# A change to a kernel

A Trainium2 kernel in raw Bass. Each change is traced through the code before it is run; then its result is given, and at the end why.

## The inputs

From the reference program:

~~~python
kernel_name = 'mk_metaformer_d1_conv_nchw128_r2_2fcd9e'
~~~

The reference program's inputs, by name, type and shape:

~~~text
x: float32 [4, 64, 32, 32]
L0_conv_offset_w: float32 [18, 64, 3, 3]
L0_conv_offset_b: float32 [18]
L0_conv_mask_w: float32 [9, 64, 3, 3]
L0_conv_mask_b: float32 [9]
L0_conv_weight: float32 [64, 64, 3, 3]
L0_conv_bn_gamma: float32 [64]
L0_conv_bn_beta: float32 [64]
L0_conv_bn_mean: float32 [64]
L0_conv_bn_var: float32 [64]
L0_ffn_sigma: float32 [16]
L0_ffn_phi: float32 [2048, 16]
L0_ffn_M_u: float32 [4, 3, 64, 64]
L0_ffn_M_phi_plus: float32 [4, 16, 64, 64]
L0_ffn_M_phi_minus: float32 [4, 16, 64, 64]
L0_ffn_log_weights: float32 [4]
L0_ffn_gumbel: float32 [4]
~~~

## The kernel

This version passes the check below. Parts that the changes do not touch are left out, as marked.

~~~python
import numpy as np
import concourse.bass as bass
from concourse import mybir
from contextlib import ExitStack
F32, F16, I32 = mybir.dt.float32, mybir.dt.float16, mybir.dt.int32
ALU, ACT, AX = mybir.AluOpType, mybir.ActivationFunctionType, mybir.AxisListType
P = 128
B, C, H, W = 4, 64, 32, 32
T = H * W
BP = B // 2
NJ = T // (2 * P)
NQ = BP * NJ
NR = 2 * NQ
BLK = 4
TAPS = 9
NOFF = 3 * TAPS
# ... lines 17 to 22 stand in the diff
BRANCHES = 4
HLEN = HALF + 2
HPAD = P + 2
HROW = HPAD + HALF + 2
START = 2
LN1_EPS, LN2_EPS, BN_EPS = 1e-6, 1e-5, 1e-5
# ... lines 29 to 32 left out
TAP_HALVES = (range(0, 5), range(5, 9))
# ... lines 34 to 36 left out
def metaformer_kernel(nc, x, offset_w, offset_b, mask_w, mask_b, weight, gamma, beta, mean, var,
                      sigma, phi, m_u, m_plus, m_minus, log_weights, gumbel, ident_in, grid_in, first_row_in, out):
    ctx = ExitStack()
    with ctx:
        def sb(name, shape, dt=F32):
            return ctx.enter_context(nc.sbuf_tensor(name, shape, dt))
        def sem(name):
            return ctx.enter_context(nc.semaphore(name))
        def dram(name, shape, dt=F32):
# ... lines 46 to 60 stand in the diff
        w_scaled = sb("w_scaled", [C, TAPS * C])
        w_main = sb("w_main", [P, 5, C])
        bn_col = sb("bn_col", [C, 2])
        bn_row = sb("bn_row", [P, 4, C])
        x_tok = sb("x_tok", [P, NQ, 2, 2, C])
        stat = sb("stat", [P, 6, 16])
        offs = sb("offs", [P, NQ, BLK, NOFF])
        mask = sb("mask", [P, NQ, BLK, TAPS])
        pos = sb("pos", [P, BLK, TAPS, 2])
        pos_i = sb("pos_i", [P, BLK, TAPS, 2], I32)
        corner = sb("corner", [P, BLK, TAPS, 2])
        frac = sb("frac", [P, BLK, TAPS, 2])
        anti = sb("anti", [P, BLK, TAPS, 2])
        my = sb("my", [P, 2, BLK, TAPS])
        idx_f = sb("idx_f", [P, BLK, TAPS])
        idx = sb("idx", [P, 2, BLK, TAPS], I32)
        G = sb("G", [P, BLK, TAPS, ROW])
        V = sb("V", [P, 2, TAPS * C])
        vT = sb("vT", [P, 2, 5, P])
# ... lines 80 to 94 left out
        mu_raw = sb("mu_raw", [C, BRANCHES, 3 * C])
# ... lines 96 to 99 left out
        filt = sb("filt", [P, K * 2 * HLEN])
        filt_h = filt[:].bitcast(F16).rearrange("s (k p h c) -> s k p h c", k=K, p=2, h=2)
        mixw = sb("mixw", [P, 4, 2, K * C])
        mixw_flat = mixw[:].rearrange("c s p k -> c (s p k)")
# ... lines 104 to 106 left out
        n_pad = n_pad_flat.rearrange("c (b y x) -> c b y x", b=BP, y=PH)
        off_ch = filt[:, late + 6408:late + 7432].rearrange("n (b s) -> n b s", b=2)
        w_raw = filt[0:C, late + 7432:late + 8008]
        x_ch = mixw_flat[:, 0:BP * T].rearrange("c (b t) -> c b t", b=BP)
# ... lines 111 to 126 stand in the diff
        s_x = [sem(f"s_x{i}") for i in range(BP)]
# ... lines 128 to 135 stand in the diff
        woff_ready, woff_turned, woff_copied = sem("woff_ready"), sem("woff_turned"), sem("woff_copied")
        w_ready, w_turned, w_copied = sem("w_ready"), sem("w_turned"), sem("w_copied")
        phi_turned, f_rows_ready, f_rows_stored = sem("phi_turned"), sem("f_rows_ready"), sem("f_rows_stored")
        diag_ready, f_scale_ready, f_scale_done = sem("diag_ready"), sem("f_scale_ready"), sem("f_scale_done")
        w_diag_ready, mats_summed, mu_summed = sem("w_diag_ready"), sem("mats_summed"), sem("mu_summed")
        mats_ready, mu_ready, uT_zeroed = sem("mats_ready"), sem("mu_ready"), sem("uT_zeroed")
        off_done, off_laid, off_turned, off_copied, mask_exp = (
            sem(n) for n in ("off_done", "off_laid", "off_turned", "off_copied", "mask_exp"))
        br_ready, br_exp = sem("br_ready"), sem("br_exp")
        idx_ready = sem("idx_ready")
        gathered = [sem(f"gathered{i}") for i in range(BLK)]
        v_ready = [sem(f"v_ready{i}") for i in range(2)]
        val_copied, y_done, y_exp, y_used, u_ready = (
            sem(n) for n in ("val_copied", "y_done", "y_exp", "y_used", "u_ready"))
        val_turned, y_convolved, y_copied = sem("val_turned"), sem("y_convolved"), sem("y_copied")
        u_turned, u_copied = sem("u_turned"), sem("u_copied")
        filt_loaded = [sem(f"filt_loaded{k}") for k in range(K)]
        conv_done = [sem(f"conv_done{i}") for i in range(2)]
        conv_copied = [sem(f"conv_copied{i}") for i in range(2)]
        pass_mixed, mixed_copied, pass_turned = sem("pass_mixed"), sem("mixed_copied"), sem("pass_turned")
        out_copied, out_stored = sem("out_copied"), [sem(f"out_stored{i}") for i in range(2)]
        dve_step = sem("dve_step")
        pool_marks, pe_marks, dve_marks, act_marks = (sem(f"{n}_marks") for n in ("pool", "pe", "dve", "act"))
# ... lines 159 to 174 stand in the diff
            sp.dma_start(first_row[:], first_row_in).then_inc(s_const, 16)
            sp.dma_start(off_bias[:, 0:2 * TAPS], ap(offset_b, 0, [[0, P], [1, 2 * TAPS]])).then_inc(s_const, 16)
# ... lines 177 to 220 stand in the diff
        def _(pool):
# ... lines 222 to 237 stand in the diff
        def _(dve):
            steps = [0]
            def link(ins):
                steps[0] += 1
                ins.then_inc(dve_step, 1)
                dve.wait_ge(dve_step, steps[0])
            def rsqrt(y, v, t):
                link(dve.tensor_scalar(t.bitcast(I32), v.bitcast(I32), 1, None, ALU.logical_shift_right))
                link(dve.tensor_scalar(y.bitcast(I32), t.bitcast(I32), -1.0, RSQRT_SEED, ALU.mult, ALU.add))
                for _ in range(3):
                    link(dve.scalar_tensor_tensor(t, y, -0.5, y, ALU.mult, ALU.mult))
                    link(dve.tensor_tensor(t, t, v, ALU.mult))
                    link(dve.scalar_tensor_tensor(y, t, 1.5, y, ALU.add, ALU.mult))
            for s in (*v_ready, y_used):
# ... lines 252 to 317 stand in the diff
                link(dve.tensor_tensor(br[:, 2, :], br[:, 0, :], br[:, 1, :], ALU.add))
                link(dve.tensor_reduce(br[:, 3, 0:1], br[:, 2, :], AX.X, ALU.max))
                dve.tensor_scalar(br[:, 4, :], br[:, 2, :], br[:, 3, 0:1], None, ALU.subtract).then_inc(br_ready, 1)
                for r in range(BRANCHES):
                    dve.memset(br[:, 8, r:r + 1], float(BRANCHES - r))
            def branch_weights():
# ... lines 324 to 348 left out
            def main_weights():
                dve.wait_ge(s_bn, 16 * 6)
                bn = bn_row[C:C + 1]
                tmp = expo[C:C + 1]
                link(dve.tensor_scalar(bn[:, 3, :], bn[:, 3, :], BN_EPS, None, ALU.add))
                rsqrt(tmp[:, 0, :], bn[:, 3, :], tmp[:, 1, :])
                link(dve.tensor_tensor(bn[:, 0, :], bn[:, 0, :], tmp[:, 0, :], ALU.mult))
                link(dve.tensor_tensor(bn[:, 2, :], bn[:, 2, :], bn[:, 0, :], ALU.mult))
                dve.tensor_tensor(w_main[C:C + 1, 4, :], bn[:, 1, :], bn[:, 2, :], ALU.subtract).then_inc(w_ready, 1)
                dve.wait_ge(s_w, 16)
                link(dve.tensor_scalar(bn_col[:, 1:2], bn_col[:, 1:2], BN_EPS, None, ALU.add))
                rsqrt(st2[0:C, 0, 0:1], bn_col[:, 1:2], st2[0:C, 1, 0:1])
                link(dve.tensor_tensor(bn_col[:, 0:1], bn_col[:, 0:1], st2[0:C, 0, 0:1], ALU.mult))
                dve.tensor_scalar(w_scaled[:].rearrange("o (t c) -> o t c", t=TAPS),
                                  w_raw.rearrange("o (c t) -> o t c", t=TAPS), bn_col[:, 0:1], None, ALU.mult
                                  ).then_inc(w_ready, 1)
# ... lines 365 to 379 left out
            def weigh(q, p, b2):
                k = 2 * p + b2
                dve.wait_ge(gathered[k], 16 * TAPS * (q + 1))
                g = G[:, k].rearrange("s t (n c) -> s (t n) c", c=C)
                w = wts[:, q % 2, k].rearrange("s t n -> s (t n)").unsqueeze(2).broadcast_to([P, 4 * TAPS, C])
                link(dve.tensor_tensor(g, g, w, ALU.mult))
                link(dve.tensor_tensor(G[:, k, :, 0:2 * C], G[:, k, :, 0:2 * C], G[:, k, :, 2 * C:4 * C], ALU.add))
                if b2 == 0:
                    dve.wait_ge(val_turned, START + 2 * q + p)
                dve.tensor_tensor(V[:, b2].rearrange("s (t c) -> s t c", c=C), G[:, k, :, 0:C], G[:, k, :, C:2 * C], ALU.add
                                  ).then_inc(v_ready[b2], 1)
# ... lines 391 to 399 left out
            def normalise(q, p):
# ... lines 401 to 411 left out
                dve.wait_ge(u_turned, START + r)
                link(dve.tensor_tensor(u, cen[:],
                                       st2[:, 4, :].unsqueeze(2).broadcast_to([P, 2, C]), ALU.mult))
                link(dve.tensor_scalar(hi, u, U_SCALE, None, ALU.mult))
                dve.scalar_tensor_tensor(lo, u, U_SCALE, hi, ALU.mult, ALU.subtract).then_inc(u_ready, 1)
# ... lines 417 to 455 stand in the diff
                if q + 1 < NQ:
                    weigh(q + 1, 0, 0)
                finish(q, 1)
                if q + 1 < NQ:
                    weigh(q + 1, 0, 1)
        @block.scalar
        def _(act):
            for i, v in enumerate((sigma, log_weights, gumbel)):
                dst = sig[:, 0, :] if i == 0 else br[:, i - 1, :]
                act.dma_start(dst, ap(v, 0, [[0, P], [1, K if i == 0 else BRANCHES]])).then_inc(s_small, 16)
            act.dma_start(w_raw, ap(weight, 0, [[C * TAPS, C], [1, C * TAPS]])).then_inc(s_w, 16)
            for i, v in enumerate((gamma, var)):
                act.dma_start(bn_col[:, i:i + 1], ap(v, 0, [[1, C], [1, 1]])).then_inc(s_bn, 16)
            for i, v in enumerate((gamma, beta, mean, var)):
                act.dma_start(bn_row[C:C + 1, i, :], ap(v, 0, [[C, 1], [1, C]])).then_inc(s_bn, 16)
            for s in (u_copied, *conv_copied):
# ... lines 472 to 521 stand in the diff
            def copy_values(r):
                act.wait_ge(val_turned, START + r + 1)
                for b2 in range(2):
                    act.copy(vT[:, b2, 0:4, :], val_ps[b2][:].rearrange("k (m s) -> k m s", m=4))
                act.copy(vT[0:C, :, 4, :], tail_ps[0:C, 0:256].rearrange("k (b s) -> k b s", b=2)).then_inc(val_copied, 1)
            def copy_convolved(r):
                act.wait_ge(y_convolved, r + 1)
                act.copy(y_chan[:], y_chan_ps).then_inc(y_copied, 1)
            def exp_y(r):
                act.wait_ge(y_done, r + 1)
                act.wait_ge(y_used, START + r)
                act.activation(expo[:], y_ps.rearrange("s (b c) -> s b c", b=2), ACT.Exp, scale=-1.0).then_inc(y_exp, 1)
            def copy_tokens(r):
                q, p = divmod(r, 2)
                act.wait_ge(u_turned, START + r + 1)
                act.copy(uT[:, p, q // NJ, 1 + P * (q % NJ):1 + P * (q % NJ) + P],
                         tok_ps[(q + p) % 2]).then_inc(u_copied, 1)
            copy_values(0)
# ... lines 540 to 550 stand in the diff
                    act.wait_ge(conv_done[b2], K * n + k + 1)
                    act.activation(u_conv[:, k % 2, b2], conv_ps[b2][:, 0:2 * P].rearrange("c (p a) -> c p a", p=2), ACT.Copy,
                                   scale=f_scale[:, k:k + 1]).then_inc(conv_copied[b2], 1)
# ... lines 554 to 562 left out
            for n in range(NQ):
# ... lines 564 to 582 left out
                act.copy(mixed[:], acc_ps[n % 2][:, 0:2 * P].rearrange("e (b a) -> e b a", b=2)).then_inc(mixed_copied, 1)
            store_pass(NQ - 1)
            for stored in out_stored:
                act.wait_ge(stored, 16 * NQ // 2)
        @block.tensor
        def _(pe):
# ... lines 589 to 603 stand in the diff
                                    ident[0:NOFF, 0:NOFF])
            last.then_inc(woff_turned, 1)
            pe.wait_ge(s_phi, 16)
            for par in range(2):
                for j in range(NJ):
                    last = pe.transpose(val_ps[par][0:K, P * j:P * j + P], phi_sb[:, j, par, :], ident)
            last.then_inc(phi_turned, 1)
# ... lines 611 to 668 stand in the diff
                        rows = slice(C * kh, C * kh + C)
                        b = 2 * p + kh
                        if r:
# ... lines 672 to 674 left out
                        pe.matmul(bank[b][:], w_diag[rows, r, 1 + p, :], m_raw[rows, r, 1],
                                  start=False, stop=(r == BRANCHES - 1), skip_group_check=True).then_inc(mats_summed, 1)
                if r:
# ... lines 678 to 686 stand in the diff
                rows = min(P, (TAPS - 2 * m) * C)
# ... lines 688 to 693 stand in the diff
                    pe.wait_ge(v_ready[b2], START + r + 1)
                pe.wait_ge(y_used, START + r)
                for b2 in range(2):
                    for m in range(4):
                        pe.transpose(val_ps[b2][:, P * m:P * m + P], V[:, b2, P * m:P * m + P], ident)
                    last = pe.transpose(tail_ps[0:C, P * b2:P * b2 + P], V[:, b2, 4 * P:4 * P + C], ident)
                last.then_inc(val_turned, 1)
            def convolve_values(r):
                pe.wait_ge(val_copied, r + 1)
                pe.sem_inc(pe_marks, 1)
                for m in range(5):
                    rows = min(P, (TAPS - 2 * m) * C + 1)
                    for b2 in range(2):
                        last = pe.matmul(y_chan_ps[C * b2:C * b2 + C, :], w_main[0:rows, m, :], vT[0:rows, b2, m, :],
                                         start=(m == 0), stop=(m == 4))
                last.then_inc(y_convolved, 1)
            def turn_convolved(r):
                pe.wait_ge(y_copied, r + 1)
                pe.transpose(y_ps, y_chan[:], ident).then_inc(y_done, 1)
            def turn_tokens(r):
                pe.wait_ge(u_ready, r + 1)
                pe.wait_ge(u_copied, START + r)
# ... lines 716 to 728 stand in the diff
                    half = slice(C * p, C * p + C)
                    for b2 in range(2):
                        last = pe.matmul(acc_ps[n % 2][C * b2:C * b2 + C, 2 * P + P * p:3 * P + P * p], ident[:, half],
                                         mixed[:, b2, :], start=False, stop=False, skip_group_check=True)
                last.then_inc(pass_turned, 1)
            for n in range(NQ):
# ... lines 735 to 768 left out
                def add_lags():
# ... lines 770 to 772 left out
                    for lag in range(3):
                        (src, shift), (src1, shift1) = [((p - lag) % 2, (p - lag) // 2) for p in range(2)]
                        for s, a0, a1 in ranges:
                            for b2 in range(2):
                                half = slice(C * b2, C * b2 + C)
                                u = uT[half, src, bp, 1 + P * j + shift + a0:1 + P * j + shift + a1]
                                u = bass.AP(u.tensor, u.offset, [u.ap[0], [(src1 - src) * BP * (1 + HALF) + shift1 - shift, 2], u.ap[-1]])
                                pe.matmul(acc[half, 2 * P:4 * P].rearrange("e (p a) -> e p a", p=2)[:, :, a0:a1], mu[half, s, lag, :], u,
                                          start=False, stop=False, skip_group_check=True)
                pe.wait_ge(u_ready, 2 * n + 1)
                pe.matmul(acc[:, 2 * P:3 * P], x_tok[:, n, 0].rearrange("s b c -> s (b c)"), swap,
                          start=True, stop=False, skip_group_check=True)
                for k in range(K):
                    convolve(k)
                    if k == ODD_TOKENS_AT:
                        turn_tokens(2 * n + 1)
# ... lines 789 to 814 left out
def constants():
    s = P - 1 - np.arange(P)
    grid = np.zeros((P, 2 * NJ, NOFF), np.float32)
    for j in range(NJ):
        for p in range(2):
# ... lines 820 to 826 stand in the diff
    import concourse.bacc as _bacc
    from concourse import mybir as _mybir
    from concourse.bass_utils import run_bass_kernel_spmd as _run
# ... lines 830 to 839 left out
~~~

## The check

Each version is built for the chip and then run in the instruction-level simulator with its race detector on. The run must end, and the outputs must be finite and agree with the reference within bounds. A version can fail by a data race, a semaphore race, a deadlock, NaN or inf, wrong values, a read of memory that it has not written, or a refusal by the build. The simulator fills memory that was never written with NaN and refuses most reads of bytes that still belong to an earlier tile.

## Change 1, to the kernel above

~~~diff
--- before.py
+++ after.py
@@ -17,6 +17,7 @@
 NCH = 32
 ROW = 4 * C
 SIDE = H + 1
+IMAGE = SIDE * W + 1
 PH, PW = H + 2, W + 2
 K = 16
 HALF = T // 2
@@ -46,15 +47,15 @@
             return nc.dram_tensor(name, shape, dt, kind="Internal").ap()
         def ap(a, offset, dims):
             return bass.AP(a.tensor, offset, dims)
-        padded = dram("padded", [B, PH, PW, C])
-        table = [dram(f"corner_table{i}", [2 * SIDE * SIDE, ROW]) for i in range(BP)]
+        table = [dram(f"corner_table{i}", [2 * IMAGE + 1, 2 * C]) for i in range(BP)]
+        corners = [t for t in table]
         hankel = dram("filter_rows", [K, 4, HROW], F16)
         ident_swap = sb("ident_swap", [P, 3, P])
         ident, swap = ident_swap[:, 0, :], ident_swap[:, 1, :]
         fold = ident_swap[:, 2, 0:C]
         grid = sb("grid", [P, 8, NOFF])
         first_row = sb("first_row", [P, BLK])
-        zeros = sb("zeros", [P, PW * C // 16])
+        zeros = sb("zeros", [C, 2 * C])
         ones = sb("ones", [K, P])
         off_bias = sb("off_bias", [P, NOFF])
         w_off = sb("w_off", [P, TAPS, NCH])
@@ -111,16 +112,17 @@
         x_rev = mixw_flat[:, BP * T:2 * BP * T].rearrange("c (b t) -> c b t", b=BP)
         w_off_dup = mixw_flat[0:NOFF, 4096:5248].rearrange("o (t h c) -> o t h c", t=TAPS, h=2)
         w_off_raw = mixw_flat[0:NOFF, 5248:5824]
-        f_rows = mixw_flat[0:K, 5824:5824 + 2 * HROW].bitcast(F16).rearrange("k (p h c) -> k p h c", p=2, h=2)
-        phi_sb = mixw_flat[:, 7112:7240].rearrange("s (j p k) -> s j p k", j=NJ, p=2)
+        centred, squared = filt[:, 0:16 * C], filt[:, 16 * C:32 * C]
+        f_rows = filt[0:K, 2048:2048 + 2 * HROW].bitcast(F16).rearrange("k (p h c) -> k p h c", p=2, h=2)
+        phi_sb = filt[:, 3400:3528].rearrange("s (j p k) -> s j p k", j=NJ, p=2)
         n_uT = sb("n_uT", [P, 2 * BP * (1 + HALF)])
         n_tok = n_uT[:, 0:NQ * 4 * C].rearrange("s (q b p c) -> s q b p c", q=NQ, b=2, p=2)
         uT = n_uT[:].rearrange("c (p b a) -> c p b a", p=2, b=BP)
         bank = [ctx.enter_context(nc.psum_tensor(f"bank{i}", [P, 512], F32)) for i in range(8)]
         conv_ps, acc_ps = bank[0:2], bank[2:4]
         val_ps, tail_ps = bank[4:6], bank[6]
-        off_bank = (bank[7], bank[4])
-        scale_ps = bank[5]
+        off_bank = ((bank[7], bank[3]), (bank[2], bank[3]))
+        scale_ps = bank[2]
         wts = bank[7][:, 0:2 * BLK * TAPS * 4].rearrange("s (z k t n) -> s z k t n", z=2, k=BLK, t=TAPS)
         tok_ps = [a[:, 256:256 + P] for a in acc_ps]
         y_ps, y_chan_ps = tail_ps[:, 256:256 + 2 * C], tail_ps[:, 384:384 + P]
@@ -128,8 +130,8 @@
         s_ident, s_const, s_woff, s_w, s_bn, s_phi, s_mats, s_small = (
             sem(n) for n in ("s_ident", "s_const", "s_woff", "s_w", "s_bn", "s_phi", "s_mats", "s_small"))
         ones_ready = sem("ones_ready")
-        zeroed, border_stored, padded_stored = sem("zeroed"), sem("border_stored"), [sem(f"padded_stored{i}") for i in range(BP)]
-        table_stored = [sem(f"table_stored{i}") for i in range(BP)]
+        zeroed, border_stored = sem("zeroed"), sem("border_stored")
+        table_stored = [[sem(f"table_stored{i}{j}") for j in range(2)] for i in range(BP)]
         x_reversed = sem("x_reversed")
         x_turned, x_copied, n_ready, n_turned, n_copied = (
             sem(n) for n in ("x_turned", "x_copied", "n_ready", "n_turned", "n_copied"))
@@ -159,16 +161,21 @@
         N_SMALL = 3
         N_MATS = 5 * BRANCHES
         block = ctx.enter_context(nc.Block())
-        def load_matrices(engine, i, m):
-            for r in range(BRANCHES):
+        def load_matrices(engine, i, m, branches):
+            for r in branches:
                 for kh in range(2):
                     engine.dma_start(m_raw[C * kh:C * kh + C, r, i, :].rearrange("d (k e) -> d k e", k=8),
                                      ap(m, (r * K + 8 * kh) * C * C, [[C, C], [C * C, 8], [1, C]])).then_inc(s_mats, 16)
+        def store_image(engine, bp, b2, cy):
+            engine.wait_ge(n_ready, b2 + 1 if bp == 0 else 3)
+            for x1 in range(2):
+                first = 1 + b2 * IMAGE + (H - 8 * NJ + 1 - cy) * W + x1
+                engine.dma_start(ap(table[bp], first * 2 * C + cy * C, [[4 * C, P], [8 * W * 2 * C, NJ], [1, C]]),
+                                 n_tok[:, NJ * bp:NJ * bp + NJ, b2, x1, :]).then_inc(table_stored[bp][b2], 16)
         @block.sync
         def _(sp):
+            sp.dma_start(x_ch[:, 0, :], ap(x, 0, [[T, P], [1, T]])).then_inc(s_x[0], 16)
             sp.dma_start(ident_swap[:], ident_in).then_inc(s_ident, 16)
-            for bp in range(BP):
-                sp.dma_start(x_ch[:, bp, :], ap(x, bp * 2 * C * T, [[T, P], [1, T]])).then_inc(s_x[bp], 16)
             sp.dma_start(w_off_raw[0:2 * TAPS, :], ap(offset_w, 0, [[C * TAPS, 2 * TAPS], [1, C * TAPS]])).then_inc(s_woff, 16)
             sp.dma_start(w_off_raw[2 * TAPS:NOFF, :], ap(mask_w, 0, [[C * TAPS, TAPS], [1, C * TAPS]])).then_inc(s_woff, 16)
             sp.dma_start(grid[:], grid_in).then_inc(s_const, 16)
@@ -177,44 +184,35 @@
             sp.dma_start(off_bias[:, 2 * TAPS:NOFF], ap(mask_b, 0, [[0, P], [1, TAPS]])).then_inc(s_const, 16)
             sp.dma_start(phi_sb, ap(phi, 0, [[2 * K, P], [2 * P * K, NJ], [1, 2 * K]]).rearrange("s j (p k) -> s j p k", p=2)
                          ).then_inc(s_phi, 16)
+            sp.dma_start(x_ch[:, 1, :], ap(x, 2 * C * T, [[T, P], [1, T]])).then_inc(s_x[1], 16)
             sp.wait_ge(zeroed, 1)
-            edge = PW * C
-            for b in range(B):
-                for r in (0, PH - 1):
-                    sp.dma_start(ap(padded, (b * PH + r) * edge, [[edge // 16, 16], [1, edge // 16]]),
-                                 zeros[0:16, :]).then_inc(border_stored, 16)
-            for col in (0, PW - 1):
-                sp.dma_start(ap(padded, edge + col * C, [[PH * edge, B], [edge, H], [1, C]]),
-                             zeros[:, 0:C]).then_inc(border_stored, 16)
-            load_matrices(sp, 0, m_plus)
-            sp.wait_ge(border_stored, 16 * (2 * B + 2))
-            def store_table(bp):
-                sp.wait_ge(n_ready, bp + 1)
-                for j in range(NJ):
-                    for b2 in range(2):
-                        b = 2 * bp + b2
-                        dst = ap(padded, ((b * PH + 1 + H - 8 * (j + 1)) * PW + 1) * C, [[edge, 8], [2 * C, 16], [1, 2 * C]])
-                        sp.dma_start(dst, n_tok[:, 4 * bp + j, b2].rearrange("s p c -> s (p c)")).then_inc(padded_stored[bp], 16)
-                sp.wait_ge(padded_stored[bp], 16 * 2 * NJ)
-                for b2 in range(2):
-                    for cy in range(2):
-                        sp.dma_start(ap(table[bp], b2 * SIDE * SIDE * ROW + cy * 2 * C, [[SIDE * ROW, SIDE], [ROW, SIDE], [1, 2 * C]]),
-                                     ap(padded, ((2 * bp + b2) * PH + cy) * edge, [[edge, SIDE], [C, SIDE], [1, 2 * C]])
-                                     ).then_inc(table_stored[bp], 16)
+            for bp in range(BP):
+                for first in (2 * C, 2 * C * (1 + H * W) + C):
+                    sp.dma_start(ap(table[bp], first, [[IMAGE * 2 * C, 2], [2 * C, W], [1, C]]), zeros[:, 0:C]
+                                 ).then_inc(border_stored, 16)
+                sp.dma_start(ap(table[bp], 0, [[IMAGE * 2 * C, 3], [1, 2 * C]]), zeros[0:3, :]).then_inc(border_stored, 16)
+            load_matrices(sp, 0, m_plus, range(BRANCHES))
+            store_image(sp, 0, 0, 0)
+            store_image(sp, 0, 1, 0)
+            load_matrices(sp, 1, m_minus, range(2, BRANCHES))
+            for r in range(BRANCHES):
+                sp.dma_start(mu_raw[:, r, :].rearrange("d (i e) -> d i e", i=3),
+                             ap(m_u, r * 3 * C * C, [[C, C], [C * C, 3], [1, C]])).then_inc(s_mats, 16)
+            for b2 in range(2):
+                for cy in range(2):
+                    store_image(sp, 1, b2, cy)
             def load_filters(ks):
                 for k in ks:
                     sp.dma_start(filt_h[:, k].rearrange("s p h c -> s (p h) c"),
                                  ap(hankel, k * 4 * HROW + HPAD - 2 - (P - 1), [[1, P], [HROW, 4], [1, HLEN]])
                                  ).then_inc(filt_loaded[k], 16)
-            store_table(0)
             sp.wait_ge(f_rows_ready, 1)
             sp.dma_start(ap(hankel, 0, [[4 * HROW, K], [1, 4 * HROW]]), f_rows.rearrange("k p h c -> k (p h c)")
                          ).then_inc(f_rows_stored, 16)
             sp.wait_ge(f_rows_stored, 16)
             load_filters(range(8))
-            store_table(1)
             sp.wait_ge(mats_summed, 4 * BRANCHES)
-            sp.wait_ge(off_turned, BP)
+            sp.wait_ge(off_turned, 2 * BP)
             sp.wait_ge(w_ready, 2)
             load_filters(range(8, K))
         @block.gpsimd
@@ -222,16 +220,20 @@
             pool.memset(zeros[:], 0.0).then_inc(zeroed, 1)
             pool.memset(n_pad_flat, 0.0)
             pool.memset(w_off[:], 0.0).then_inc(zeroed, 1)
+            pool.wait_ge(border_stored, 16 * 3 * BP)
             for bp in range(BP):
-                pool.wait_ge(table_stored[bp], 16 * 4)
                 for q in range(4 * bp, 4 * bp + 4):
-                    pool.wait_ge(idx_ready, q + 1)
+                    if q:
+                        pool.wait_ge(idx_ready, q + 2)
                     for k in range(BLK):
                         pool.wait_ge(v_ready[k % 2], START + 2 * q + k // 2 - 1)
-                        pool.sem_inc(pool_marks, 1)
+                        if q == 0 and k < 2:
+                            pool.wait_ge(idx_ready, k + 1)
+                        if q % NJ == 0 and k < 2:
+                            pool.wait_ge(table_stored[bp][k], 16 * 4)
                         for tap in range(TAPS):
                             pool.indirect_dma_start(
-                                G[:, k, tap, :], None, table[bp],
+                                G[:, k, tap, :], None, corners[bp],
                                 bass.IndirectOffsetOnAxis(ap=idx[:, q % 2, k, tap:tap + 1], axis=0)
                             ).then_inc(gathered[k], 16)
         @block.vector
@@ -252,66 +254,73 @@
                 dve.sem_inc(s, START)
             dve.memset(ones[:], 1.0).then_inc(ones_ready, 1)
             dve.memset(f_rows, 0.0)
-            for bp in range(BP):
+            def reverse_pixels(bp):
                 dve.wait_ge(s_x[bp], 16)
                 dve.tensor_copy(x_rev[:, bp, :], x_ch[:, bp, ::-1]).then_inc(x_reversed, 1)
+            reverse_pixels(0)
             dve.wait_ge(s_woff, 32)
             raw = w_off_raw.rearrange("o (c t) -> o t c", t=TAPS)
             dve.tensor_copy(w_off_dup[:, :, 0, :], raw)
             dve.tensor_copy(w_off_dup[:, :, 1, :], raw).then_inc(woff_ready, 1)
-            def normalise_pixels(bp):
-                qs = slice(4 * bp, 4 * bp + 4)
-                xs = x_tok[:, qs].rearrange("s q p b c -> s (q p b) c")
-                ns = n_tok[:, qs, :, ::-1].rearrange("s q b p c -> s q p b c")
-                tmp = V[:].rearrange("s b n -> s (b n)")[:, 0:16 * C].rearrange("s (g c) -> s g c", c=C)
-                cent = vT[:].rearrange("s b m n -> s (b m n)")[:, 0:16 * C].rearrange("s (g c) -> s g c", c=C)
+            def normalise_pixels(bp, b2s):
+                g = 8 * len(b2s)
+                images = slice(b2s[0], b2s[-1] + 1)
+                at = slice(8 * b2s[0], 8 * b2s[0] + g)
+                qs = slice(NJ * bp, NJ * bp + NJ)
+                xs = x_tok[:, qs, :, images].rearrange("s q p b c -> s (q p) b c")
+                cent = centred[:, C * 8 * b2s[0]:C * (8 * b2s[0] + g)].rearrange("s (g b c) -> s g b c", g=8, c=C)
+                tmp = squared[:, C * 8 * b2s[0]:C * (8 * b2s[0] + g)].rearrange("s (g b c) -> s g b c", g=8, c=C)
+                st = [stat[:, i, at].rearrange("s (g b) -> s g b", g=8) for i in range(6)]
+                shape = [P, 8, len(b2s), C]
                 dve.wait_ge(x_copied, 2 * (bp + 1))
-                link(dve.tensor_reduce(stat[:, 0, :], xs, AX.X, ALU.add))
-                link(dve.tensor_scalar(stat[:, 1, :], stat[:, 0, :], 1.0 / C, None, ALU.mult))
-                link(dve.tensor_tensor(cent, xs, stat[:, 1, :].unsqueeze(2).broadcast_to([P, 16, C]), ALU.subtract))
+                link(dve.tensor_reduce(st[0], xs, AX.X, ALU.add))
+                link(dve.tensor_scalar(st[1], st[0], 1.0 / C, None, ALU.mult))
+                link(dve.tensor_tensor(cent, xs, st[1].unsqueeze(3).broadcast_to(shape), ALU.subtract))
                 link(dve.tensor_tensor(tmp, cent, cent, ALU.mult))
-                link(dve.tensor_reduce(stat[:, 2, :], tmp, AX.X, ALU.add))
-                link(dve.tensor_scalar(stat[:, 3, :], stat[:, 2, :], 1.0 / C, LN1_EPS, ALU.mult, ALU.add))
-                rsqrt(stat[:, 4, :], stat[:, 3, :], stat[:, 5, :])
-                c5 = cent.rearrange("s (q p b) c -> s q p b c", q=4, p=2)
-                r5 = stat[:, 4, :].rearrange("s (q p b) -> s q p b", q=4, p=2)
-                for p in range(2):
-                    last = dve.tensor_tensor(n_tok[:, qs, :, 1 - p, :], c5[:, :, p], r5[:, :, p].unsqueeze(3).broadcast_to([P, 4, 2, C]), ALU.mult)
+                link(dve.tensor_reduce(st[2], tmp, AX.X, ALU.add))
+                link(dve.tensor_scalar(st[3], st[2], 1.0 / C, LN1_EPS, ALU.mult, ALU.add))
+                rsqrt(stat[:, 4, at], stat[:, 3, at], stat[:, 5, at])
+                for b2 in b2s:
+                    for p in range(2):
+                        last = dve.tensor_tensor(n_tok[:, qs, b2, 1 - p, :][:, ::-1],
+                                                 cent.rearrange("s (q p) b c -> s q p b c", p=2)[:, :, p, b2 - b2s[0]],
+                                                 st[4].rearrange("s (q p) b -> s q p b", p=2)[:, :, p, b2 - b2s[0]].unsqueeze(2).broadcast_to([P, NJ, C]),
+                                                 ALU.mult)
                 last.then_inc(n_ready, 1)
-            def offsets(bp):
-                dve.wait_ge(off_turned, bp + 1)
-                for b2 in range(2):
-                    dst = offs[:, 4 * bp:4 * bp + 4, b2::2, :].rearrange("s (g j) p n -> s g (j p) n", g=2)
-                    src = off_bank[bp][:, 256 * b2:256 * b2 + 256].rearrange("s (m g n) -> s g m n", m=4, g=2)
-                    last = dve.tensor_tensor(dst, grid[:].rearrange("s (g m) n -> s g m n", g=2), src[:, :, :, 0:NOFF], ALU.subtract)
-                last.then_inc(off_copied, 1)
-                dve.wait_ge(off_copied, bp + 1)
+            def offsets(bp, b2):
+                dve.wait_ge(off_turned, 2 * bp + b2 + 1)
+                dst = offs[:, 4 * bp:4 * bp + 4, b2::2, :].rearrange("s (g j) p n -> s g (j p) n", g=2)
+                src = off_bank[bp][b2][:, 0:256].rearrange("s (m g n) -> s g m n", m=4, g=2)
+                dve.tensor_tensor(dst, grid[:].rearrange("s (g m) n -> s g m n", g=2), src[:, :, :, 0:NOFF], ALU.subtract).then_inc(off_copied, 1)
+                dve.wait_ge(off_copied, 2 * bp + b2 + 1)
             def masks(bp):
                 m = mask[:, 4 * bp:4 * bp + 4].rearrange("s q k t -> s (q k t)")
                 dve.wait_ge(mask_exp, bp + 1)
                 link(dve.tensor_scalar(m, m, 1.0, None, ALU.add))
                 link(dve.reciprocal(m, m))
-            def positions(q, masks=None):
-                slot = q % 2
-                o, mk = offs[:, q], mask[:, q]
-                pk = pos[:].rearrange("s k t a -> s k (t a)")
-                link(dve.tensor_scalar(pk, o[:, :, 0:2 * TAPS], 0.0, float(H + 1), ALU.max, ALU.min))
-                link(dve.tensor_copy(pos_i[:], pos[:]))
-                link(dve.tensor_tensor(corner[:], pos_i[:], pos[:], ALU.is_gt))
-                link(dve.tensor_tensor(corner[:], pos_i[:], corner[:], ALU.subtract))
-                link(dve.tensor_scalar(corner[:], corner[:], float(H), None, ALU.min))
-                dve.tensor_tensor(frac[:], pos[:], corner[:], ALU.subtract)
-                link(dve.scalar_tensor_tensor(idx_f[:], corner[:, :, :, 0], float(SIDE), corner[:, :, :, 1], ALU.mult, ALU.add))
-                dve.tensor_tensor(idx[:, slot], idx_f[:], first_row[:].unsqueeze(2).broadcast_to([P, BLK, TAPS]), ALU.add
+            def positions(q, ks=slice(0, BLK)):
+                o = offs[:, q, ks, 0:2 * TAPS].rearrange("s k (t a) -> s k t a", a=2)
+                n = o.shape[1]
+                at, at_i, low = pos[:, ks], pos_i[:, ks], corner[:, ks]
+                link(dve.tensor_scalar(at, o, 0.0, float(H + 1), ALU.max, ALU.min))
+                link(dve.tensor_copy(at_i, at))
+                link(dve.tensor_tensor(low, at_i, at, ALU.is_gt))
+                link(dve.tensor_tensor(low, at_i, low, ALU.subtract))
+                link(dve.tensor_scalar(low, low, float(H), None, ALU.min))
+                dve.tensor_tensor(frac[:, ks], at, low, ALU.subtract)
+                link(dve.scalar_tensor_tensor(idx_f[:, ks], low[:, :, :, 0], float(W), low[:, :, :, 1], ALU.mult, ALU.add))
+                dve.tensor_tensor(idx[:, q % 2, ks], idx_f[:, ks], first_row[:, ks].unsqueeze(2).broadcast_to([P, n, TAPS]), ALU.add
                                   ).then_inc(idx_ready, 1)
-                if masks:
-                    masks()
+            def weights(q):
+                slot, mk = q % 2, mask[:, q]
                 link(dve.tensor_scalar(anti[:], frac[:], -1.0, 1.0, ALU.mult, ALU.add))
+                dve.scalar_tensor_tensor(anti[:, :, :, 1], corner[:, :, :, 1], 0.5, anti[:, :, :, 1], ALU.is_gt, ALU.mult)
+                dve.scalar_tensor_tensor(frac[:, :, :, 1], corner[:, :, :, 1], W - 0.5, frac[:, :, :, 1], ALU.is_lt, ALU.mult)
                 dve.tensor_tensor(my[:, 0], mk, anti[:, :, :, 0], ALU.mult)
                 link(dve.tensor_tensor(my[:, 1], mk, frac[:, :, :, 0], ALU.mult))
                 for cy in range(2):
-                    dve.tensor_tensor(wts[:, slot, :, :, 2 * cy], my[:, cy], anti[:, :, :, 1], ALU.mult)
-                    last = dve.tensor_tensor(wts[:, slot, :, :, 2 * cy + 1], my[:, cy], frac[:, :, :, 1], ALU.mult)
+                    dve.tensor_tensor(wts[:, slot, :, :, cy], my[:, cy], anti[:, :, :, 1], ALU.mult)
+                    last = dve.tensor_tensor(wts[:, slot, :, :, 2 + cy], my[:, cy], frac[:, :, :, 1], ALU.mult)
                 link(last)
             def branch_logits():
                 dve.wait_ge(s_small, 16 * N_SMALL)
@@ -417,39 +426,49 @@
             def finish(q, p):
                 activate(q, p)
                 normalise(q, p)
+            normalise_pixels(0, (0,))
+            normalise_pixels(0, (1,))
+            reverse_pixels(1)
             dve.wait_ge(s_const, 64)
             link(dve.tensor_tensor(grid[:], grid[:], off_bias[:].unsqueeze(1).broadcast_to([P, 8, NOFF]), ALU.subtract))
-            normalise_pixels(0)
             branch_logits()
+            offsets(0, 0)
+            positions(0, slice(0, BLK, 2))
+            branch_weights()
+            offsets(0, 1)
+            positions(0, slice(1, BLK, 2))
+            masks(0)
+            weights(0)
+            positions(1)
+            weights(1)
+            normalise_pixels(1, (0, 1))
+            weigh(0, 0, 0)
+            main_weights()
+            weigh(0, 0, 1)
             filter_rows()
+            offsets(1, 0)
+            offsets(1, 1)
+            dve.wait_ge(n_ready, 3)
+            dve.memset(vT[C:C + 1, :, 4, :], 1.0).then_inc(ones_ready, 1)
+            weigh(0, 1, 0)
+            finish(0, 0)
+            weigh(0, 1, 1)
             spectrum_scales()
-            offsets(0)
-            positions(0, lambda: masks(0))
-            branch_weights()
-            normalise_pixels(1)
-            dve.wait_ge(n_ready, BP)
-            dve.memset(vT[C:C + 1, :, 4, :], 1.0).then_inc(ones_ready, 1)
-            main_weights()
-            weigh(0, 0, 0)
-            offsets(1)
-            positions(1)
-            weigh(0, 0, 1)
-            dve.wait_ge(n_turned, 4)
-            dve.wait_ge(padded_stored[1], 16 * 2 * NJ)
-            dve.memset(uT[:, :, :, 0:1], 0.0).then_inc(uT_zeroed, 1)
             dve.wait_ge(f_scale_ready, 1)
             dve.scalar_tensor_tensor(f_scale[:], scale_ps[:, 0:K], 1.0 / U_SCALE, sig[:, 3, :], ALU.mult, ALU.mult
                                      ).then_inc(f_scale_done, 1)
-            weigh(0, 1, 0)
-            finish(0, 0)
-            weigh(0, 1, 1)
+            dve.wait_ge(n_turned, 8)
+            for b2 in range(2):
+                dve.wait_ge(table_stored[1][b2], 16 * 4)
+            dve.memset(uT[:, :, :, 0:1], 0.0).then_inc(uT_zeroed, 1)
+            finish(0, 1)
             masks(1)
             weigh(1, 0, 0)
-            finish(0, 1)
             weigh(1, 0, 1)
             for q in range(1, NQ):
                 if q + 1 < NQ:
                     positions(q + 1)
+                    weights(q + 1)
                 weigh(q, 1, 0)
                 finish(q, 0)
                 weigh(q, 1, 1)
@@ -472,50 +491,54 @@
                 act.sem_inc(s, START)
             act.wait_ge(ones_ready, 1)
             act.activation(f_max[:, 0:1], ones[:, 0:1], ACT.Exp)
-            for g in range(4):
-                bp, jj = divmod(g, 2)
-                act.wait_ge(x_turned, g + 1)
-                act.copy(x_tok[:, 4 * bp + 2 * jj:4 * bp + 2 * jj + 2].rearrange("s q p b c -> s (q p b c)"),
-                         bank[g][:]).then_inc(x_copied, 1)
+            def copy_pixels(bp):
+                for jj in range(2):
+                    act.wait_ge(x_turned, 2 * bp + jj + 1)
+                    act.copy(x_tok[:, 4 * bp + 2 * jj:4 * bp + 2 * jj + 2].rearrange("s q p b c -> s (q p b c)"),
+                             bank[jj][:]).then_inc(x_copied, 1)
+            copy_pixels(0)
             act.wait_ge(woff_turned, 1)
             act.wait_ge(zeroed, 2)
             act.copy(w_off[:, :, 0:NOFF], bank[6][:, 0:TAPS * NOFF].rearrange("c (t n) -> c t n", t=TAPS)).then_inc(woff_copied, 1)
-            load_matrices(act, 1, m_minus)
-            for r in range(BRANCHES):
-                act.dma_start(mu_raw[:, r, :].rearrange("d (i e) -> d i e", i=3),
-                              ap(m_u, r * 3 * C * C, [[C, C], [C * C, 3], [1, C]])).then_inc(s_mats, 16)
-            def lay_out_normalised(bp):
+            load_matrices(act, 1, m_minus, range(2))
+            store_image(act, 0, 0, 1)
+            def lay_out_normalised(bp, b2):
+                half = slice(C * b2, C * b2 + C)
                 for jj in range(2):
-                    act.wait_ge(n_turned, 2 * bp + jj + 1)
+                    act.wait_ge(n_turned, 2 * (2 * bp + b2) + jj + 1)
                     for p in range(2):
-                        last = act.copy(n_pad[:, bp, 17 - 16 * jj:33 - 16 * jj, 2 - p:2 - p + W - 1:2],
-                                        bank[2 + jj][:, 256 * p:256 * p + 256].rearrange("c (y x) -> c y x", x=16))
+                        last = act.copy(n_pad[half, bp, 17 - 16 * jj:33 - 16 * jj, 2 - p:2 - p + W - 1:2],
+                                        bank[2 + jj][half, 256 * p:256 * p + 256].rearrange("c (y x) -> c y x", x=16))
                     last.then_inc(n_copied, 1)
-            def lay_out_offsets(bp):
-                act.wait_ge(off_done, bp + 1)
+            def lay_out_offsets(bp, b2):
+                act.wait_ge(off_done, 2 * bp + b2 + 1)
                 if bp:
-                    act.wait_ge(off_turned, bp)
-                act.copy(off_ch[:, 0, :], bank[0][:])
-                act.copy(off_ch[:, 1, :], bank[1][:]).then_inc(off_laid, 1)
+                    act.wait_ge(off_turned, b2 + 1)
+                act.copy(off_ch[:, b2, :], bank[b2][:]).then_inc(off_laid, 1)
             def exp_masks(bp):
-                act.wait_ge(off_copied, bp + 1)
+                act.wait_ge(off_copied, 2 * (bp + 1))
                 qs = slice(4 * bp, 4 * bp + 4)
                 act.activation(mask[:, qs].rearrange("s q k t -> s (q k) t"),
                                offs[:, qs].rearrange("s q k n -> s (q k) n")[:, :, 2 * TAPS:NOFF], ACT.Exp).then_inc(mask_exp, 1)
-            lay_out_normalised(0)
+            lay_out_normalised(0, 0)
+            lay_out_offsets(0, 0)
+            store_image(act, 0, 1, 1)
+            lay_out_normalised(0, 1)
             act.wait_ge(br_ready, 1)
             act.activation(br[:, 5, :], br[:, 4, :], ACT.Exp, accum_out=br[:, 3, 1:2]).then_inc(br_exp, 1)
-            lay_out_offsets(0)
+            lay_out_offsets(0, 1)
             exp_masks(0)
-            act.wait_ge(f_rows_stored, 16)
+            copy_pixels(1)
             for r in range(BRANCHES):
                 for b in range(4):
                     act.wait_ge(mats_summed, 4 * r + b + 1)
                     act.copy(mixw[:, 3 - r, b // 2, 512 * (b % 2):512 * (b % 2) + 512], bank[b][:]).then_inc(mats_ready, 1)
                 act.wait_ge(mu_summed, r + 1)
                 act.copy(mu[:, 3 - r].rearrange("d i e -> d (i e)"), bank[6][:, 0:3 * C]).then_inc(mu_ready, 1)
-            lay_out_normalised(1)
-            lay_out_offsets(1)
+            for b2 in range(2):
+                lay_out_normalised(1, b2)
+            for b2 in range(2):
+                lay_out_offsets(1, b2)
             act.wait_ge(w_turned, 1)
             act.copy(w_main[:, 0:4, :], bank[6][:, 0:4 * C].rearrange("k (t o) -> k t o", t=4))
             act.copy(w_main[0:C, 4, :], bank[6][0:C, 4 * C:5 * C]).then_inc(w_copied, 1)
@@ -540,11 +563,11 @@
             copy_convolved(0)
             exp_y(0)
             exp_masks(1)
-            act.wait_ge(uT_zeroed, 1)
-            copy_tokens(0)
             copy_values(1)
             copy_convolved(1)
             exp_y(1)
+            act.wait_ge(uT_zeroed, 1)
+            copy_tokens(0)
             act.wait_ge(f_scale_done, 1)
             def copy_products(n, k):
                 for b2 in range(2):
@@ -589,15 +612,17 @@
             for s in (val_turned, u_turned):
                 pe.sem_inc(s, START)
             pe.wait_ge(s_ident, 16)
-            for g in range(4):
-                bp, jj = divmod(g, 2)
-                if jj == 0:
-                    pe.wait_ge(x_reversed, bp + 1)
-                for j2 in range(2):
-                    for p in range(2):
-                        t = T - 255 - 256 * (2 * jj + j2) - p
-                        last = pe.transpose(bank[g][:, P * (2 * j2 + p):P * (2 * j2 + p) + P], x_rev[:, bp, t:t + 255:2], ident)
-                last.then_inc(x_turned, 1)
+            def turn_pixels(bp):
+                pe.wait_ge(x_reversed, bp + 1)
+                if bp:
+                    pe.wait_ge(off_laid, 2)
+                for jj in range(2):
+                    for j2 in range(2):
+                        for p in range(2):
+                            t = T - 255 - 256 * (2 * jj + j2) - p
+                            last = pe.transpose(bank[jj][:, P * (2 * j2 + p):P * (2 * j2 + p) + P], x_rev[:, bp, t:t + 255:2], ident)
+                    last.then_inc(x_turned, 1)
+            turn_pixels(0)
             pe.wait_ge(woff_ready, 1)
             for t in range(TAPS):
                 last = pe.transpose(bank[6][:, NOFF * t:NOFF * t + NOFF], w_off_dup[:, t].rearrange("o h c -> o (h c)"),
@@ -611,58 +636,53 @@
             def keep_warm(n):
                 for _ in range(n):
                     pe.matmul(bank[6][:, 0:3 * P], ident, ident_swap[:].rearrange("s m c -> s (m c)"), start=True, stop=True)
-            def turn_normalised(bp):
-                pe.wait_ge(n_ready, bp + 1)
-                pe.wait_ge(x_copied, 4)
+            def turn_normalised(bp, b2):
+                pe.wait_ge(n_ready, b2 + 1 if bp == 0 else 3)
                 if bp:
                     pe.wait_ge(mats_ready, 4 * BRANCHES)
                 for jj in range(2):
                     for j2 in range(2):
                         for p in range(2):
-                            for b2 in range(2):
-                                last = pe.matmul(bank[2 + jj][C * b2:C * b2 + C, 256 * p + P * (1 - j2):256 * p + P * (1 - j2) + P],
-                                                 n_tok[:, 4 * bp + 2 * jj + j2, b2, 1 - p, :], ident, start=True, stop=True)
+                            last = pe.matmul(bank[2 + jj][C * b2:C * b2 + C, 256 * p + P * (1 - j2):256 * p + P * (1 - j2) + P],
+                                             n_tok[:, NJ * bp + NJ - 1 - 2 * jj - j2, b2, 1 - p, :], ident, start=True, stop=True)
                     last.then_inc(n_turned, 1)
-            def convolve_offsets(bp):
-                pe.wait_ge(n_copied, 2 * (bp + 1))
-                if bp:
-                    pe.wait_ge(off_laid, bp)
-                pe.wait_ge(woff_copied, 1)
+            def convolve_offsets(bp, b2):
+                half = slice(C * b2, C * b2 + C)
+                pe.wait_ge(n_copied, 2 * (2 * bp + b2 + 1))
                 for t in range(len(TAP_HALVES[0])):
-                    for b2 in range(2):
-                        for tg in range(2):
-                            if t == len(TAP_HALVES[tg]):
-                                continue
-                            tap = TAP_HALVES[tg][t]
-                            dy, dx = divmod(tap, 3)
-                            for jj in range(2):
-                                half = slice(C * b2, C * b2 + C)
-                                y0, x0 = 18 - 16 * jj - dy, 2 - dx
-                                a = n_pad[half, bp, y0:y0 + 16, x0:x0 + W - 1:2]
-                                a = bass.AP(a.tensor, a.offset, [a.ap[0], [1, 2], *a.ap[1:]])
-                                group = NCH * (2 * tg + jj)
-                                last = pe.matmul(bank[b2][group:group + NCH, :], w_off[half, tap, :], a,
-                                                 start=(t == 0), stop=(tap == TAP_HALVES[tg][-1]))
+                    for tg in range(2):
+                        if t == len(TAP_HALVES[tg]):
+                            continue
+                        tap = TAP_HALVES[tg][t]
+                        dy, dx = divmod(tap, 3)
+                        for jj in range(2):
+                            y0, x0 = 18 - 16 * jj - dy, 2 - dx
+                            a = n_pad[half, bp, y0:y0 + 16, x0:x0 + W - 1:2]
+                            a = bass.AP(a.tensor, a.offset, [a.ap[0], [1, 2], *a.ap[1:]])
+                            group = NCH * (2 * tg + jj)
+                            last = pe.matmul(bank[b2][group:group + NCH, :], w_off[half, tap, :], a,
+                                             start=(t == 0), stop=(tap == TAP_HALVES[tg][-1]))
                 last.then_inc(off_done, 1)
-            def turn_offsets(bp):
-                pe.wait_ge(off_laid, bp + 1)
-                if bp:
-                    pe.wait_ge(off_copied, bp)
-                for b2 in range(2):
-                    for j2 in range(2):
-                        for p in range(2):
-                            col = 64 * (4 * b2 + 2 * j2 + p)
-                            src = 256 * (1 - p) + P * (1 - j2)
-                            last = pe.matmul(off_bank[bp][:, col:col + 64], off_ch[:, b2, src:src + P], fold, start=True, stop=True)
+            def turn_offsets(bp, b2):
+                pe.wait_ge(off_laid, 2 * bp + b2 + 1)
+                for j2 in range(2):
+                    for p in range(2):
+                        col = 64 * (2 * j2 + p)
+                        src = 256 * (1 - p) + P * (1 - j2)
+                        last = pe.matmul(off_bank[bp][b2][:, col:col + 64], off_ch[:, b2, src:src + P], fold, start=True, stop=True)
                 last.then_inc(off_turned, 1)
             pe.wait_ge(woff_copied, 1)
             keep_warm(WARM_UP)
-            turn_normalised(0)
-            keep_warm(1)
-            convolve_offsets(0)
-            turn_offsets(0)
+            for b2 in range(2):
+                turn_normalised(0, b2)
+                keep_warm(1)
+                convolve_offsets(0, b2)
+                turn_offsets(0, b2)
+            turn_pixels(1)
             pe.wait_ge(w_diag_ready, 1)
             pe.wait_ge(s_mats, 16 * N_MATS)
+            pe.wait_ge(x_copied, 4)
+            pe.wait_ge(off_copied, 2)
             for r in range(BRANCHES):
                 for p in range(2):
                     for kh in range(2):
@@ -678,9 +698,12 @@
                     pe.wait_ge(mu_ready, r)
                 pe.matmul(bank[6][:, 0:3 * C], w_diag[0:C, r, 0, :], mu_raw[:, r, :], start=(r == 0),
                           stop=(r == BRANCHES - 1), skip_group_check=True).then_inc(mu_summed, 1)
-            turn_normalised(1)
-            convolve_offsets(1)
-            turn_offsets(1)
+            for b2 in range(2):
+                turn_normalised(1, b2)
+            for b2 in range(2):
+                convolve_offsets(1, b2)
+            for b2 in range(2):
+                turn_offsets(1, b2)
             pe.wait_ge(w_ready, 2)
             pe.wait_ge(mu_ready, BRANCHES)
             for m in range(5):
@@ -688,6 +711,7 @@
                 last = pe.transpose(bank[6][0:rows, C * m:C * m + C], w_scaled[:, P * m:P * m + rows], ident[0:C, 0:C])
             last.then_inc(w_turned, 1)
             pe.wait_ge(diag_ready, 1)
+            pe.wait_ge(off_copied, 2 * BP)
             pe.matmul(scale_ps[:, 0:K], ones[:], f_diag[:], start=True, stop=True).then_inc(f_scale_ready, 1)
             def turn_values(r):
                 for b2 in range(2):
@@ -716,13 +740,12 @@
                 pe.matmul(tok_ps[(r + 1) // 2 % 2], u_tok[:], swap, start=True, stop=True).then_inc(u_turned, 1)
             pe.wait_ge(w_copied, 1)
             pe.wait_ge(ones_ready, 2)
-            pe.wait_ge(f_scale_done, 1)
             for r in range(2):
                 turn_values(r)
                 convolve_values(r)
                 turn_convolved(r)
-                if r == 0:
-                    turn_tokens(r)
+            pe.wait_ge(f_scale_done, 1)
+            turn_tokens(0)
             def turn_pass(n):
                 pe.wait_ge(mixed_copied, n + 1)
                 for p in range(2):
@@ -820,7 +843,7 @@
             for t in range(TAPS):
                 grid[:, 2 * j + p, 2 * t] = H + 1 - (8 * j + s // 16 + t // 3)
                 grid[:, 2 * j + p, 2 * t + 1] = W + 1 - (2 * (s % 16) + p + t % 3)
-    first = np.array([k % 2 * SIDE * SIDE for k in range(BLK)], np.float32)
+    first = np.array([k % 2 * IMAGE for k in range(BLK)], np.float32)
     return {"ident": np.stack([np.eye(P), np.eye(P)[::-1], np.tile(np.eye(C), (2, 2))], 1).astype(np.float32), "grid": grid, "first_row": np.tile(first, (P, 1))}
 def kernel(**inputs):
     import numpy as _np
~~~

### Trace

1. Hunks in order:
   - `IMAGE`=1057; `table` becomes `[2115, 2*C]` with `corners` naming the same APs; `padded` is dropped; `zeros` becomes [64,128].
   - `centred`, `squared`, `f_rows`, `phi_sb` go into `filt`.
   - `off_bank` becomes banks 7,3 then 2,3; `scale_ps` becomes bank 2.
   - `table_stored` becomes a 2x2 set of semaphores; `store_image` is added.
   - SP: border stores, split matrix loads, new waits.
   - Pool: new wait counts.
   - DVE: pixels and offsets per image, `positions` and `weights` split, new order.
   - ACT and PE: per-image stages, waits moved.
   - Constants: `first` uses `IMAGE`.

2. Table coverage. NJ=1024/256=4, so `first = 1 + b2*1057 + (1-cy)*32 + x1`. For cy=0, image 0, rows 33..1056 are written; for cy=1, rows 1..1024. Borders: offset `2*C` fills row 1..32 half 0, offset `2*C*(1+H*W)+C` fills rows 1025..1056 half 1, and the three-row store fills rows 0, 1057, 2114. Every half of all 2115 rows has exactly one writer. The largest index is 32*32+32+1057=2113, and 4C elements from there end with row 2114. Full coverage, in bounds.

3. Are the wrapped columns harmless? Corner x=0 reads the previous image row's last pixel on the left; `corner > 0.5` zeroes `anti`. Corner x=32 reads the next row on the right; `corner < 31.5` zeroes `frac`. Those pixels are finite (step 2), so 0 times them is 0. The gathered order is (x0:cy0,cy1),(x1:cy0,cy1), and `wts` index `cy` takes `anti` x, `2 + cy` takes `frac` x. The order agrees.

4. Token order. `n_tok[...][:, ::-1]` now reverses q, the store walks j ascending with step `8*W*2*C`, and PE reads `NJ*bp+NJ-1-2*jj-j2`. For j=0, s=0, x1=0 the entry is the image's pixel 0, as the old `H - 8*(j+1)` gave. `x_tok` q and p strides (256, 128) merge, so `(q p)` is legal. `n_ready` ends at 1, 2, 3, which the waits `b2 + 1` and 3 match.

5. The gather operand. `G[:, k, tap, :]` has 4C=256 elements, while `corners[bp]` rows have 2C=128. Does the indirect DMA read 256 contiguous elements from index*128? The layout in steps 2 and 3 is built for exactly that. If the size came from the source row instead, a shape check or half-filled rows would follow. The printed lines do not settle the builder's rule, and the Trainium skill does not say. This stays the open risk.

6. Pool waits. Border: 3 stores x 2 tables = 96 = `16 * 3 * BP`. Images: two `x1` times two `cy`, 64 per semaphore. `idx_ready`: even half 1, odd half 2, `positions(1)` 3, so q waits q+2. k=0 starts before image 1 is stored; its indices stay in rows 0..1057, of which 1057 is border, so no byte of image 1's stores is touched. k=2 comes after the k=1 waits. `idx` slot 0 is rewritten by `positions(2)` only after `weigh(0, 1, 1)` waited for the last q=0 gather.

7. `filt` reuse. `centred` and `squared` fill 0..2048, `f_rows` 2048..3336, `phi_sb` 3400..3528. `load_filters(range(8))` writes 0..8224. SP has waited `n_ready` 3 (last reader of `centred`) and `f_rows_stored`. `phi_sb` is read by PE before `phi_turned`, which `filter_rows` needs for its input, though its body is left out. `late` is also left out; its late parts reach late+8008 within 16448. ACT's removed `f_rows_stored` wait guarded `f_rows` in `mixw`, which has moved; `x_rev` is protected by PE's `x_copied` 4 before `mats_summed`.

8. PSUM banks.
   - Bank 3 for `turn_offsets(0,1)`: `n_copied` 4 precedes it. Banks 2/3 for the matrices: `off_copied` 2. Banks 0/1: `off_laid` 2 before `turn_pixels(1)`, `x_copied` 4 after.
   - `turn_normalised(0,1)` writes partitions 64..127, after `n_copied` 2 in any case. Banks 2/3 for `turn_offsets(1,*)`: `n_copied` 8.
   - Bank 2 scale: `off_copied` 4 before, and `turn_tokens(0)`, which writes bank 2, after `f_scale_done`. The skill's PSUM page demands guarding by bank and quadrant; each pair has a wait.
   - Bank 7 passes from offsets to `wts` on DVE, after `off_copied`; PE has no later user of it.
   - Banks 4/5: `turn_values(0)` overwrites phi's turned rows only after `ones_ready` 2, which follows `filter_rows` on DVE.

9. Deadlock: does PE wait on something DVE does after `finish(0, 0)`? PE waits `diag_ready` before `turn_values(0)`, and `finish(0, 0)` needs `y_exp`. If `diag_ready` came from `spectrum_scales`, now after `finish(0, 0)`, a cycle would close. Its incrementing line is left out; `f_diag` goes with the filter maxima and `sig[:, 3, :]` with the sigma scales, so no cycle can be asserted. `f_scale_done` on PE was moved behind both value rounds, and DVE produces it before `finish(0, 1)`. `finish(0, 1)` needs `u_turned` START+1 from `turn_tokens(0)`, which needs `u_ready` 1 and `f_scale_done`: both earlier. ACT reaches `exp_y(1)` before `uT_zeroed`, which DVE gives after `n_turned` 8 and `table_stored[1]`, both from queues that do not depend on ACT's later work.

10. Early cycle: `normalise_pixels(1)` needs `x_copied` 4, so `exp_masks(0)`, so `off_copied` 2; DVE did `offsets(0, 1)` before. `branch_weights` needs `br_exp`, which ACT gives after `n_turned` 4 and `br_ready`. `gathered[1]` needs ACT's `store_image(act, 0, 1, 1)`, waiting only `n_ready` 2. `s_mats`: 8+8+4=20 loads, `N_MATS`=20. No cycle.

11. DVE same-engine hazards. The skill's VectorE page warns that an unsynchronised read after write on this engine reads stale. In `weights`, the masked `anti` and `frac` writes touch component 1; `my` reads component 0; `link` on `my[:, 1]` stands between them and the `wts` reads. `anti` is linked before `frac` changes. `frac`'s write in `positions` precedes a linked `idx_f`. Closed.

12. Forecast: counts, coverage and bank hand-overs close in the printed lines. The riskiest new access is the 4C gather from 2C rows with image 1 still being stored; its bounds are closed by `2 * IMAGE + 1` and its order by `table_stored[bp][k]`. What remains is the operand shape, which would show as a build refusal. A pass is somewhat more likely.

Verdict before the run: it passes the check (chance of passing: 60 in 100).

### Result

The version failed with a data race.

~~~text
PsumBankConflict: PSUM bank conflict (core 0): Activation READ(bank2) and the earlier PE WRITE(bank2) both use PSUM bank 2, partitions 0-31, and nothing orders them: the earlier instruction is PE instruction #250 and engine Activation is only synchronized with PE instructions through #249.
Prior Instruction I-3768 :  PE Matmult wait:S[u_ready]>=1 out=[dt.float32@bank2_set+256:[[512, 128], [1, 128]]] in=[dt.float32@ident_swap_set+128:[[384, 128], [1, 128]], dt.float32@x_tok_set:[[2048, 128], [1, 128]]] start_tensor_calc=True stop_tensor_calc=False tile_size=(128, 128) tile_position=(0, 0) 
Current Instruction I-2727 : ACT TensorCopy wait:S[u_turned]>=3 out=[dt.float32@n_uT_set+1:[[2052, 128], [1, 128]]] in=[dt.float32@bank2_set+256:[[512, 128], [1, 128]]]  update:S[u_copied]++1
~~~

## Trying a fix

ACT's read of bank 2 from column 256, waiting for `u_turned` 3, is `copy_tokens(0)`. PE #250, waiting for `u_ready` 1, is pass 0's `start=True` matmul of `x_tok` against `swap`. It follows `turn_tokens(0)` into the same `acc_ps[0]` columns. Before the change ACT ran `copy_tokens(0)` ahead of `copy_values(1)` and `copy_convolved(1)`, and PE's wait for `y_copied` 2 in `turn_convolved(1)` carried that read. The change put the copy behind `exp_y(1)`, and `turn_tokens(0)` behind both value rounds, so neither PE wait covers it; step 8 checked only the scale's hand-over. PE needs `u_copied` at `START + 1` before pass 0. `turn_tokens(1)` waits for that count too late. A wait right after `turn_tokens(0)` keeps the new order and leaves later passes alone.

~~~diff
--- before.py
+++ after.py
@@ -747,4 +747,5 @@
             pe.wait_ge(f_scale_done, 1)
             turn_tokens(0)
+            pe.wait_ge(u_copied, START + 1)
             def turn_pass(n):
                 pe.wait_ge(mixed_copied, n + 1)
~~~

`u_copied` starts at `START`, and `copy_tokens(0)` raises it to 3, so pass 0 can no longer overwrite its source. That copy needs `u_turned` 3, just issued by PE, and `uT_zeroed`, which DVE gives after `f_scale_done` without any later PE work; no cycle closes. Later passes keep their order. The remaining risk is a second fault hidden behind this one, in left-out pass code or the gather's values. Chance of passing: 80 in 100.

The patched version passed the check.

The run confirms that the added wait removes the bank 2 conflict and closes no cycle in the simulator; the patched version was not run on a chip. It cures the fault, because PE now waits for the read itself. PE gives up any overlap of `copy_tokens(0)` with its work in pass 0, from the `x_tok` matmul on. Moving `copy_tokens(0)`, and `turn_tokens(0)` together with the wait for `f_scale_done` ahead of it, back between the value rounds would restore the old order, but take back part of the change.

## Why change 1 failed

The deciding rule is the check's, and the Trainium skill's PSUM page agrees: two engines' accesses to one bank and quadrant must be ordered. Before the change, `val_copied` 2, which `convolve_values(1)` waits for, also came behind the copy on ACT's in-order queue.

On a chip (not run) overlap would raise `PSUM_COLLISION` with wrong reads; even without overlap the matmul could replace the tokens before ACT copies them.

The trace in hindsight. Step 8 went wrong. It says "each pair has a wait", but its chain for bank 2, through the matrices, the offsets and the scale product, ends at `turn_tokens(0)`; it never asked who reads those tokens and which PE write comes next.

Step 9 noticed that "ACT reaches `exp_y(1)` before `uT_zeroed`", but tested the move only for deadlock, not for the order that ACT's later increments had carried.

The print shows it: `tok_ps` is columns 256 to 383 of `acc_ps`, the main loop writes `acc[:, 2 * P:3 * P]`, and the wait above it is `u_ready`, which DVE raises before the tokens are even turned.

Step 7's "late+8008 within 16448" rests on a `late` that is not printed. Step 5's open doubt about the 4C gather applies to the patched version too, and did not make it fail. The count of 20 matrix loads in step 10 holds (8+4+4+4). Step 4's "the image's pixel 0" is wrong as worded: `x_rev` is reversed, so the token at j=0, s=0, x1=0 is pixel 1023 of `x`, and the old expression gave that first place at j=3, not j=0; the layout still agrees. Step 12's "bank hand-overs close" repeats the error of step 8.

To carry over. When a read is moved later on one engine's queue, check whether the next writer's order after it rested on an increment that used to follow the read and now comes before it. In PSUM that covers every access to the same bank and quadrant by another engine. A wait on an earlier stage such as `u_ready` does not replace it.
